# A change to a kernel

A Trainium2 kernel in raw Bass. Each change is traced through the code before it is run; then its result is given, and at the end why.

## The inputs

The reference program's inputs, by name, type and shape:

~~~text
x: float32 [6250, 256]
src: int32 [100000]
dst: int32 [100000]
edge_weight: float32 [100000]
L0_gnn_W_l: float32 [256, 256]
L0_gnn_b_l: float32 [256]
L0_gnn_W_r: float32 [256, 256]
L0_gnn_b_r: float32 [256]
L0_gnn_att: float32 [8, 32]
L0_gnn_bias: float32 [256]
L0_ffn_Wg: float32 [256, 8]
L0_ffn_bg: float32 [8]
L0_ffn_W1: float32 [8, 256, 512]
L0_ffn_b1: float32 [8, 512]
L0_ffn_W2: float32 [8, 512, 256]
L0_ffn_b2: float32 [8, 256]
~~~

## The kernel

This version passes the check below. Parts that the changes do not touch are left out, as marked.

~~~python
from contextlib import ExitStack
import concourse.bass as bass
from concourse import mybir
F32 = mybir.dt.float32
BF16 = mybir.dt.bfloat16
I32 = mybir.dt.int32
U32 = mybir.dt.uint32
ALU = mybir.AluOpType
ACT = mybir.ActivationFunctionType
AX = mybir.AxisListType
P = 128
N, D = 6250, 256
E = 100000
H, C = 8, 32
EXPERTS, HID = 8, 512
KD = D // P
KH = HID // P
SLOPE = 0.2
EPS = 1e-5
NT = 50
NODE_TILES = -(-N // P)
ET = -(-E // P)
EPAD = ET * P
ITEMS = -(-(ET + NODE_TILES - 1) // 64) * 64
QI = -(-ITEMS // P)
BLOCKS = P // H
U = ITEMS // BLOCKS
SCAN = U * P
PAD_DST = NODE_TILES * P - 1
# ... lines 30 to 35 stand in the diff
    def __call__(self, ins, constant=None):
        self.n += 1
        ins.then_inc(self.sem, 1)
        if constant is not None:
            goal = self.eng.to_reg(self.base + self.n)
            self.eng.wait_ge(constant, 1)
            self.eng.wait_ge(self.sem, goal)
            return
        self.eng.wait_ge(self.sem, self.base + self.n)
UN = 4
class Step:
# ... lines 47 to 49 left out
    def ahead(self, by):
        return Step(self.i, self.c + by)
    def slot(self, ring):
        return self.c % ring
    def turn(self, ring):
        return self.i * (UN // ring) + self.c // ring
def wait(eng, sem, value):
    if not (isinstance(value, int) and value <= 0):
        eng.wait_ge(sem, value)
def pipeline(eng, steps, stages):
    most, least = max(a for a, _ in stages), min(a for a, _ in stages)
    def at(i, c):
        for by, stage in stages:
            g = Step(i, c + by)
            if not isinstance(i, int) or 0 <= g.n < steps:
                stage(g)
    turns = (steps - max(most, 0)) // UN
    for c in range(-most, UN):
        at(0, c)
    with eng.Fori(1, turns) as i:
        for c in range(UN):
            at(i, c)
    for c in range(turns * UN, steps - least):
        at(0, c)
def build(nc, x, src, dst, edge_weight, W_l, b_l, W_r, b_r, att, bias, Wg, bg, W1, b1, W2, b2, out):
    with ExitStack() as whole:
        def keep(name, shape, dt=F32):
            return whole.enter_context(nc.sbuf_tensor(name, shape, dt))
        def dram(name, shape, dt=F32):
            return nc.dram_tensor(name, shape, dt, kind="Internal").ap()
        d = dict(
            src=dram("src_tiles", (ET, P), I32), dst=dram("dst_tiles", (ET, P), I32),
            weight=dram("weight_tiles", (ET, P)),
            key=dram("item_keys", (1 + QI * P * P, 1)),
            log_weight=dram("item_log_weights", (QI * P, P)), breaks=dram("item_breaks", (QI * P * P, 1), BF16),
# ... lines 85 to 91 stand in the diff
            iota=keep("iota_row", [P, P]), ones=keep("ones_row", [1, P]),
            X=keep("X", [P, NT, D]),
            slot_of=keep("slot_of", [P, NT, 2], I32), tile_expert=keep("tile_expert", [1, P], I32),
        )
        constants(nc, s)
        with ExitStack() as graph:
            def held(name, shape, dt=F32):
                s[name] = graph.enter_context(nc.sbuf_tensor(name, shape, dt))
            held("jrow", [1, QI * P], I32)
# ... lines 101 to 106 stand in the diff
                s["srcs"] = scope.enter_context(nc.sbuf_tensor("item_src", [P, QI * P], I32))
                schedule(nc, d, s, x, src, dst, edge_weight, W_l, b_l, W_r, b_r, bias)
                s["right"] = scope.enter_context(nc.sbuf_tensor("right_rows", [P, NT, 3, D], BF16))
                project(nc, d, s, W_l, b_l, W_r, b_r, bias)
                scores(nc, d, s, att)
            segment_softmax(nc, d, s)
            held("acc", [P, NT, D + H])
            aggregate(nc, d, s)
            with nc.sbuf_tensor("w1", [P, EXPERTS, KD, HID], F32) as s["w1"], \
                    nc.sbuf_tensor("b1_column", [P, EXPERTS, KH], F32) as s["b1"]:
                route(nc, s, Wg, bg, W1, b1)
                with nc.sbuf_tensor("w2", [P, EXPERTS, KH, D], F32) as s["w2"]:
# ... lines 119 to 121 left out
def constants(nc, s):
    set_, ramp = nc.alloc_semaphore("const_set"), nc.alloc_semaphore("const_ramp")
    with nc.Block() as block:
        @block.gpsimd
        def _(pool):
            nc.gpsimd.memset(s["ident"][:, :], 0.0).then_inc(set_, 1)
            nc.gpsimd.memset(s["identb"][:, :], 0.0).then_inc(set_, 1)
            nc.gpsimd.memset(s["ones"][:, :], 1.0)
            nc.gpsimd.iota(s["iota"][:, :], [[1, P]], base=0, channel_multiplier=0,
                           allow_small_or_imprecise_dtypes=True).then_inc(ramp, 1)
            pool.wait_ge(set_, 2)
            for m in ("ident", "identb"):
                nc.gpsimd.affine_select(out=s[m][:, :], in_=s[m][:, :], compare_op=ALU.not_equal, fill=1.0,
                                        base=0, pattern=[[-1, P]], channel_multiplier=1).then_inc(ramp, 1)
            pool.wait_ge(ramp, 3)
def schedule(nc, d, s, x, src, dst, edge_weight, W_l, b_l, W_r, b_r, bias):
    sem = nc.alloc_semaphore
# ... lines 139 to 146 left out
    stored, row_in, dve, numbered = sem("stored"), sem("row_in"), sem("dve_schedule"), sem("numbered")
    with ExitStack() as scope:
        def sb(name, shape, dt=F32):
            return scope.enter_context(nc.sbuf_tensor(name, shape, dt))
# ... lines 151 to 166 left out
        t_idx, j_idx, base = sb("t_idx", [P, QI], I32), sb("j_idx", [P, QI], I32), sb("base", [P, QI])
# ... lines 168 to 177 left out
        with nc.Block() as block:
            @block.gpsimd
            def _(pool):
                nc.gpsimd.memset(s["X"][:, N // P:NT, :], 0.0).then_inc(cleared, 1)
# ... lines 182 to 186 left out
                nc.gpsimd.iota(number[:, :], [[P, QI]], base=0, channel_multiplier=1,
                               allow_small_or_imprecise_dtypes=True).then_inc(numbered, 1)
                pool.wait_ge(items_done, 1)
                pool.wait_ge(padded, 16 * 6)
                for q in range(QI):
                    for i, (rows, table) in enumerate(((rows_d, "dst"), (rows_s, "src"), (rows_w, "weight"))):
                        nc.gpsimd.indirect_dma_start(
                            out=rows[:, q, :], out_offset=None, in_=d[table][:, :],
                            in_offset=bass.IndirectOffsetOnAxis(ap=t_idx[:, q:q + 1], axis=0),
                        ).then_inc(gathered[i], 16)
            @block.sync
            def _(sp):
# ... lines 199 to 205 left out
                sp.dma_start(d["key"][0:1, :], pad_k[:, :]).then_inc(stored, 16)
# ... lines 207 to 212 left out
                sp.dma_start(d["node_tile"].rearrange("(q p) o -> p (q o)", p=P), j_idx[:, :],
                             allow_slow_non_contiguous=True).then_inc(stored, 16)
                sp.wait_ge(local_done, 2)
                sp.dma_start(d["key"][1:1 + QI * P * P, :].rearrange("(q p e) o -> p q (e o)", p=P, q=QI),
                             key[:, :, :]).then_inc(stored, 16)
                sp.wait_ge(stored, 16 * 3)
# ... lines 219 to 223 left out
                sp.dma_start(d["log_weight"].rearrange("(q p) e -> p q e", p=P), rows_w[:, :, :]).then_inc(stored, 16)
                sp.wait_ge(breaks_done, 1)
                sp.dma_start(d["breaks"].rearrange("(q p e) o -> p q (e o)", p=P, q=QI), breaks[:, :, :]).then_inc(stored, 16)
                sp.wait_ge(stored, 16 * 5)
                sp.wait_ge(row_in, 16)
            @block.tensor
            def _(pe):
                pe.wait_ge(ends_done, 1)
                for a in range(2):
                    for b in range(2):
                        last = nc.tensor.matmul(ps[:, 2 * a + b, 0:half], s["ones"][0:1, :],
                                                offs[0:1, a, b * half:(b + 1) * half], start=True, stop=True)
                last.then_inc(spread, 1)
                for i in range(2 * QI):
                    pe.wait_ge(local_done, 1 if i < QI else 3)
                    if i >= 2:
                        pe.wait_ge(turned_copied, i - 1)
                    from_ = local if i < QI else sf
                    nc.tensor.transpose(pt[:, i % 2, 0:P], from_[:, i % QI, :], s["ident"][:, :]).then_inc(turned, 1)
            @block.scalar
            def _(act):
                full = N // P
                act.wait_ge(padded, 16 * 6)
                act.dma_start(s["X"][:, 0:full, :], x[0:full * P, :].rearrange("(t p) f -> p t f", p=P)).then_inc(s["x_in"], 16)
                act.wait_ge(cleared, 1)
                act.dma_start(s["X"][0:N - full * P, full, :], x[full * P:N, :]).then_inc(s["x_in"], 16)
# ... lines 250 to 255 left out
                for i in range(2 * QI):
                    act.wait_ge(turned, i + 1)
                    to = (s["dl"] if i < QI else s["srcs"])[:, (i % QI) * P:(i % QI + 1) * P]
                    nc.scalar.activation(to, pt[:, i % 2, 0:P], ACT.Copy).then_inc(turned_copied, 1)
# ... lines 260 to 262 left out
            def _(v):
# ... lines 264 to 280 left out
                v.wait_ge(numbered, 1)
# ... lines 282 to 291 left out
                nc.vector.tensor_scalar(j_idx[:, :], jt[:, :], float(NT - 1), None, ALU.min).then_inc(items_done, 1)
# ... lines 293 to 299 left out
                for q in range(QI):
                    last = nc.vector.tensor_scalar(local[:, q, :], df[:, q, :], base[:, q:q + 1], None, ALU.subtract)
                last.then_inc(local_done, 1)
                v.wait_ge(local_done, 1)
                step(nc.vector.tensor_scalar(live[:, :, :], local[:, :, :], 0.0, None, ALU.is_ge))
                step(nc.vector.scalar_tensor_tensor(live[:, :, :], local[:, :, :], float(P), live[:, :, :],
                                                    ALU.is_lt, ALU.mult))
                step(nc.vector.scalar_tensor_tensor(key[:, :, :], df[:, :, :], 1.0, live[:, :, :],
                                                    ALU.add, ALU.mult))
# ... lines 309 to 318 left out
                nc.vector.scalar_tensor_tensor(rows_w[:, :, :], no_weight[:, :, :], -BIG, rows_w[:, :, :],
                                               ALU.mult, ALU.add).then_inc(weights_done, 1)
                v.wait_ge(keys_back, 16)
                step(nc.vector.tensor_tensor(live[:, :, :], with_last[:, :, :], key[:, :, :], ALU.not_equal))
                nc.vector.tensor_scalar(breaks[:, :, :], live[:, :, :], -BIG, None, ALU.mult).then_inc(breaks_done, 1)
# ... lines 324 to 330 left out
def project(nc, d, s, W_l, b_l, W_r, b_r, bias):
    sem = nc.alloc_semaphore
    w_in = s["p_w_in"]
    zero_set, zeroed = sem("zero_set"), sem("zeroed")
# ... lines 335 to 337 left out
    stored = [sem(f"left_stored{i}") for i in range(4)]
    with ExitStack() as scope:
        def sb(name, shape, dt=F32):
            return scope.enter_context(nc.sbuf_tensor(name, shape, dt))
        X = s["X"]
        W, bb, mv, std = s["W"], s["bb"], s["mv"], s["std"]
# ... lines 344 to 350 stand in the diff
        def row(g):
            return X[:, bass.ds(g.n, 1), :].rearrange("p a f -> p (a f)")
        def part(g, c):
            return s["right"][:, bass.ds(g.n, 1), c, :].rearrange("p a f -> p (a f)")
# ... lines 355 to 361 stand in the diff
                    nc.gpsimd.tensor_tensor(row(g), row(g), bb[:, 2 * D:3 * D], ALU.add).then_inc(residual, 1)
# ... lines 363 to 372 stand in the diff
                    clear(g.n)
                pipeline(sp, NT, [(0, store)])
                for t in range(NT, SLOT_TILES // 2):
                    clear(t)
                sp.wait_ge(zeroed, 16 * (SLOT_TILES // 2))
                for k in range(4):
                    sp.wait_ge(stored[k], 16 * len(range(k, NT, 4)))
            @block.vector
            def _(v):
                v.wait_ge(w_in, 80)
                def norm(g):
                    wait(v, turned, g.n - 1)
                    nc.vector.tensor_scalar(xn[:, g.slot(2), :], row(g), mv[:, bass.ds(g.n, 1), 0],
                                            std[:, 2, bass.ds(g.n, 1)], ALU.subtract, ALU.mult).then_inc(normed, 1)
                def add_biases(g):
                    wait(v, projected, g.n + 1)
                    wait(v, stored[g.slot(4)], g.turn(4) * 16)
# ... lines 390 to 403 left out
                pipeline(v, NT, [(2, norm), (0, add_biases), (-1, take_high), (-2, take_middle)])
# ... lines 405 to 421 left out
            def _(pe):
                pe.wait_ge(w_in, 80)
                def turn(g):
                    wait(pe, normed, g.n + 1)
                    wait(pe, turned_copied, g.n - 1)
                    for h in range(KD):
                        last = nc.tensor.transpose(pt[:, g.slot(2), h * P:(h + 1) * P],
                                                   xn[:, g.slot(2), h * P:(h + 1) * P], s["ident"][:, :])
                    last.then_inc(turned, 1)
# ... lines 431 to 438 left out
G = 4
RING = 4
# ... lines 441 to 444 left out
def scores(nc, d, s, att):
    sem = nc.alloc_semaphore
    att_in, att_set = sem("att_in"), sem("att_set")
    listed = sem("listed")
# ... lines 449 to 453 left out
    with ExitStack() as scope:
        def sb(name, shape, dt=F32):
            return scope.enter_context(nc.sbuf_tensor(name, shape, dt))
        def pb(name, shape, dt=F32):
            return scope.enter_context(nc.psum_tensor(name, shape, dt))
        idx = sb("idx", [P, RING, G], I32)
        rows = sb("rows", [P, RING, G, D])
        hots = sb("hots", [P, 2, G, P], BF16)
        hotT = sb("hotT", [P, 2, G, P], BF16)
        S = sb("S", [P, G * D])
# ... lines 464 to 470 left out
        with nc.Block() as block:
            @block.gpsimd
            def _(pool):
                nc.gpsimd.memset(attm[:, :, :], 0.0).then_inc(att_set, 1)
                def gather(g):
                    r = g.slot(RING)
                    goals = ((listed, g.n + 1),
                             (spilled[r], g.turn(RING) * 16),
                             (summed, g.n - (RING - 1)))
                    goals = [(m, v if isinstance(v, int) else pool.to_reg(v)) for m, v in goals]
# ... lines 481 to 483 left out
                    for n in range(G):
                        nc.gpsimd.indirect_dma_start(
                            out=rows[:, r, n, :], out_offset=None, in_=d["left"][:, :],
                            in_offset=bass.IndirectOffsetOnAxis(ap=idx[:, r, n:n + 1], axis=0),
# ... lines 488 to 490 left out
            def _(sp):
                sp.wait_ge(att_set, 1)
                for h in range(H):
                    at = h * C
# ... lines 495 to 497 left out
                def spill(g):
                    r = g.slot(RING)
                    wait(sp, gathered[r], (g.turn(RING) + 1) * (16 * G))
                    sp.dma_start(d["rows"][bass.ds(g.n, 1), :, :].rearrange("a p f -> (a p) f"),
                                 rows[:, r, :, :].rearrange("p g f -> p (g f)")).then_inc(spilled[r], 16)
# ... lines 503 to 506 left out
            def _(v):
# ... lines 508 to 514 left out
                def add_and_leak(g):
                    r = g.slot(RING)
                    wait(v, spread, g.n + 1)
                    wait(v, gathered[r], (g.turn(RING) + 1) * (16 * G))
# ... lines 519 to 524 left out
                    nc.vector.scalar_tensor_tensor(L[:, g.slot(2), :], S[:, :], SLOPE, S[:, :],
                                                   ALU.mult, ALU.max).then_inc(leaked, 1)
                def list_sources(g):
                    r = g.slot(RING)
                    wait(v, gathered[r], g.turn(RING) * (16 * G))
                    nc.vector.tensor_copy(idx[:, r, :], s["srcs"][:, bass.ds(g.n * G, G)]).then_inc(listed, 1)
# ... lines 531 to 548 left out
            def _(pe):
# ... lines 550 to 557 left out
                def spread_rows(g):
# ... lines 559 to 575 left out
                def score(g):
                    wait(pe, turned_copied, g.n + 1)
                    wait(pe, kept, g.n)
                    for n in range(G):
                        for h in range(KD):
                            at = (n * KD + h) * P
# ... lines 582 to 586 left out
def segment_softmax(nc, d, s):
    sem = nc.alloc_semaphore
# ... lines 589 to 595 left out
    with ExitStack() as scope:
        def sb(name, shape, dt=F32):
            return scope.enter_context(nc.sbuf_tensor(name, shape, dt))
        A = sb("m_A", [P, SCAN])
        R = sb("m_R", [P, SCAN + 1])
# ... lines 601 to 603 left out
        rows = sb("m_rows", [1, 8, P])
# ... lines 605 to 607 left out
        with nc.sbuf_tensor("m_breaks", [BLOCKS, SCAN + 1], BF16) as breaks:
# ... lines 609 to 617 left out
        with nc.Block() as block:
            @block.sync
            def _(sp):
                sp.dma_start(breaks[:, 0:SCAN], d["breaks"][0:BLOCKS * SCAN, :]
                             .rearrange("(b e) o -> b (e o)", b=BLOCKS)).then_inc(inputs_in, 16)
                sp.dma_start(breaks[:, SCAN:SCAN + 1], d["breaks"][SCAN:SCAN + (BLOCKS - 1) * SCAN + 1, :][::SCAN, :],
                             allow_slow_non_contiguous=True).then_inc(inputs_in, 16)
                for h in range(H):
                    sp.dma_start(M[h * BLOCKS:(h + 1) * BLOCKS, :], d["log_weight"][0:ITEMS, :]
                                 .rearrange("(b u) e -> b (u e)", b=BLOCKS)).then_inc(logs_in, 16)
                for i, at in enumerate((1, SCAN)):
                    sp.dma_start(end_keys[:, i:i + 1, :].rearrange("a i b -> a (i b)"),
                                 d["key"][at:at + (BLOCKS - 1) * SCAN + 1, :][::SCAN, :].rearrange("b o -> o b"),
                                 allow_slow_non_contiguous=True).then_inc(ends_in, 16)
            @block.vector
            def _(v):
                step = Chain(v, dve)
                nc.vector.tensor_copy(to_heads[:, :].rearrange("p (h b) -> p h b", h=H),
                                      s["identb"][0:BLOCKS, 0:BLOCKS].unsqueeze(1)
                                      .to_broadcast([BLOCKS, H, BLOCKS])).then_inc(spreads, 1)
                def flatten(g):
                    wait(v, turned, g.n - 1)
                    nc.vector.tensor_copy(flat[:, g.slot(2), :].rearrange("p (u h b) -> p u h b", u=BY, h=H),
                                          by_block[:, bass.ds(g.n * BY, BY), :, :]).then_inc(flattened, 1)
# ... lines 642 to 662 left out
                def pass_on(onward):
                    to, from_ = slice(1, BLOCKS), slice(0, BLOCKS - 1)
                    if not onward:
                        to, from_ = from_, to
# ... lines 667 to 671 left out
                    nc.vector.tensor_scalar(rows[:, 3, :], rows[:, 3, :], -BIG, None, ALU.max).then_inc(to_col, 1)
# ... lines 673 to 700 left out
            def _(act):
                def copy_breaks(g):
                    wait(act, turned, g.n + 1)
                    nc.scalar.activation(of_turn(R, g), pb[:, g.slot(2), :], ACT.Copy).then_inc(breaks_copied, 1)
                pipeline(act, turns, [(0, copy_breaks)])
                nc.scalar.preload_act_table_set("natural_log_exp_and_others")
                def exp(g):
                    wait(act, shifted, g.n + 1)
                    nc.scalar.activation(flat[:, g.slot(2), :], flat[:, g.slot(2), :], ACT.Exp).then_inc(expd, 1)
                pipeline(act, turns, [(0, exp)])
            @block.tensor
            def _(pe):
                pe.wait_ge(spreads, 1)
                pe.wait_ge(inputs_in, 32)
                def turn(g):
                    wait(pe, flattened, g.n + 1)
                    wait(pe, scores_copied, g.n - 1)
                    wait(pe, breaks_copied, g.n - 1)
                    nc.tensor.matmul(pb[:, g.slot(2), :], to_heads[:, :], of_turn(breaks, g), start=True, stop=True)
                    for n in range(BY):
                        last = nc.tensor.transpose(pt[:, g.slot(2), n * P:(n + 1) * P],
                                                   flat[:, g.slot(2), n * P:(n + 1) * P], s["ident"][:, :])
                    last.then_inc(turned, 1)
# ... lines 724 to 727 left out
                for r in range(2):
# ... lines 729 to 734 left out
                    nc.tensor.matmul(pr[:, 0:1], rows[0:1, 3, :], s["ones"][0:1, 0:1], start=True, stop=True).then_inc(col, 1)
# ... lines 736 to 743 left out
def aggregate(nc, d, s):
    sem = nc.alloc_semaphore
# ... lines 746 to 748 left out
    summed, added = sem("a_summed"), sem("a_added")
    with ExitStack() as scope:
        def sb(name, shape, dt=F32):
            return scope.enter_context(nc.sbuf_tensor(name, shape, dt))
        rows = sb("a_rows", [P, RING, G, D])
# ... lines 754 to 757 left out
        acc = s["acc"]
        ps = scope.enter_context(nc.psum_tensor("a_ps", [P, 2, G, 512], F32))
        with nc.Block() as block:
            @block.gpsimd
            def _(pool):
                nc.gpsimd.memset(unit[:, :], 1.0).then_inc(cleared, 1)
                def weigh(g):
                    wait(pool, summed, g.n - (RING - 1))
                    wait(pool, loaded[g.slot(RING)], (g.turn(RING) + 1) * 16)
                    for n in range(G):
                        last = nc.gpsimd.tensor_tensor(
                            W[:, g.slot(RING), n, 0:D].rearrange("p (h c) -> p h c", c=C),
                            rows[:, g.slot(RING), n, 0:D].rearrange("p (h c) -> p h c", c=C),
                            s["alpha"][:, bass.ds(g.n * G + n, 1), :].rearrange("p a h -> p (a h)")
                            .unsqueeze(2).to_broadcast([P, H, C]), ALU.mult)
                    last.then_inc(weighted, 1)
                pipeline(pool, GROUPS, [(0, weigh)])
            @block.sync
            def _(sp):
                def load(g):
                    r = g.slot(RING)
                    wait(sp, weighted, g.n - (RING - 1))
                    sp.dma_start(rows[:, r, :, :].rearrange("p g f -> p (g f)"),
                                 d["rows"][bass.ds(g.n, 1), :, :].rearrange("a p f -> (a p) f")).then_inc(loaded[r], 16)
                pipeline(sp, GROUPS, [(0, load)])
# ... lines 783 to 800 left out
            def _(v):
                nc.vector.memset(acc[:, :, :], 0.0).then_inc(added, 2)
                regs = [nc.vector.alloc_register(f"acc_tile{n}") for n in range(UN * G)]
                tiles = []
                def add(n, half):
                    def stage(g):
                        if n == 0 and half == 0:
                            if g.c % UN == 0:
                                tiles[:] = node_tiles(nc.vector, regs, s, g)
                            wait(v, summed, g.n + 1)
                        to = acc[:, bass.ds(tiles[g.c % UN * G + n], 1), cut[half]:cut[half + 1]].rearrange("p a f -> p (a f)")
                        wait(v, added, g.n * (2 * G) + (2 * n + half + 1))
                        nc.vector.tensor_tensor(to, to, ps[:, g.slot(2), n, cut[half]:cut[half + 1]],
                                                ALU.add).then_inc(added, 1)
                    return stage
# ... lines 816 to 819 left out
            def _(pe):
                def sum_(g):
                    wait(pe, weighted, g.n + 1)
                    wait(pe, weights_put, g.n + 1)
                    wait(pe, hot, g.n + 1)
                    wait(pe, added, (g.n - 1) * (2 * G) + 2)
                    for n in range(G):
                        last = nc.tensor.matmul(ps[:, g.slot(2), n, 0:D + H], hots[:, g.slot(RING), n, :],
                                                W[:, g.slot(RING), n, :], start=True, stop=True)
                    last.then_inc(summed, 1)
                pipeline(pe, GROUPS, [(0, sum_)])
def route(nc, s, Wg, bg, W1, b1):
    sem = nc.alloc_semaphore
    measured = sem("r_measured")
    gate_in, dve, inverted, divided, added = sem("r_gate_in"), sem("dve_route"), sem("r_inverted"), sem("r_divided"), sem("r_added")
    sqrt_ready, sqrt_done, listed = sem("r_sqrt_ready"), sem("r_sqrt_done"), sem("r_listed")
# ... lines 836 to 838 left out
    with ExitStack() as scope:
        def sb(name, shape, dt=F32):
            return scope.enter_context(nc.sbuf_tensor(name, shape, dt))
        X, acc = s["X"], s["acc"]
# ... lines 843 to 848 left out
        before, every = sb("r_before", [P, P]), sb("r_every", [P, P])
# ... lines 850 to 856 left out
        both = sb("r_both", [P, NT, EXPERTS])
# ... lines 858 to 860 left out
        slot = sb("r_slot", [P, NT, EXPERTS])
# ... lines 862 to 868 left out
        with nc.Block() as block:
            @block.gpsimd
            def _(pool):
# ... lines 872 to 874 left out
                nc.gpsimd.iota(lane[:, :, :], [[0, NT], [1, EXPERTS]], base=0, channel_multiplier=0,
                               allow_small_or_imprecise_dtypes=True).then_inc(consts, 1)
                nc.gpsimd.iota(token[:, :], [[P, NT]], base=0, channel_multiplier=1,
                               allow_small_or_imprecise_dtypes=True).then_inc(consts, 1)
                pool.wait_ge(consts, 5)
                nc.gpsimd.affine_select(out=before[:, :], in_=before[:, :], compare_op=ALU.is_gt, fill=0.0,
                                        base=0, pattern=[[1, P]], channel_multiplier=-1).then_inc(consts, 1)
                pool.wait_ge(inverted, 1)
                def divide(g):
                    a = acc[:, bass.ds(g.n, 1), 0:D].rearrange("p a (h c) -> p (a h) c", h=H)
                    nc.gpsimd.tensor_tensor(a, a, inv[:, bass.ds(g.n, 1), :].rearrange("p a h -> p (a h)")
                                            .unsqueeze(2).to_broadcast([P, H, C]), ALU.mult).then_inc(divided, 1)
                pipeline(pool, NT, [(0, divide)])
            @block.sync
            def _(sp):
                sp.dma_start(wg[:, :, :], Wg.rearrange("(k p) e -> p k e", p=P)).then_inc(gate_in, 16)
                sp.dma_start(bgb[:, :], bg.partition_broadcast(P)).then_inc(gate_in, 16)
                for e in range(EXPERTS):
                    sp.dma_start(s["b1"][:, e, :], b1[e, :].rearrange("(m p) -> p m", p=P),
                                 allow_slow_non_contiguous=True).then_inc(w_in, 16)
                    sp.dma_start(s["w1"][:, e, :, :], W1[e, :, :].rearrange("(k p) f -> p k f", p=P)).then_inc(w_in, 16)
            @block.vector
            def _(v):
# ... lines 898 to 904 left out
                def add(g):
                    wait(v, divided, g.n + 1)
                    nc.vector.tensor_tensor(row(g), row(g), sums(g), ALU.add).then_inc(added, 1)
                def take_stats(g):
                    wait(v, added, g.n + 1)
                    nc.vector.bn_stats(stats[:, bass.ds(g.n, 1), :].rearrange("p a k -> p (a k)"), row(g)).then_inc(measured, 1)
# ... lines 911 to 913 left out
                def norm(g):
                    wait(v, turned, g.n - 3)
                    wait(v, listed, g.n - 3)
                    nc.vector.tensor_scalar(staged[:, g.slot(4), :], row(g), mv[:, bass.ds(g.n, 1), 0],
                                            std[:, 2, bass.ds(g.n, 1)], ALU.subtract, ALU.mult).then_inc(normed, 1)
# ... lines 919 to 936 left out
                nc.vector.tensor_tensor(both[:, :, :], pick[0][:, :, :], pick[1][:, :, :], ALU.add).then_inc(masked, 1)
# ... lines 938 to 957 left out
                step(nc.vector.tensor_copy(s["slot_of"][:, :, :], slot_f[:, :, :]))
                step(nc.vector.tensor_scalar(expert_f[:, :], s["iota"][0:1, :], tiles_cum[0:1, 0:1], None, ALU.is_ge))
                for e in range(1, EXPERTS - 1):
                    step(nc.vector.scalar_tensor_tensor(expert_f[:, :], s["iota"][0:1, :], tiles_cum[0:1, e:e + 1],
                                                        expert_f[:, :], ALU.is_ge, ALU.add))
                step(nc.vector.tensor_copy(s["tile_expert"][:, :], expert_f[:, :]))
            @block.scalar
            def _(act):
                act.wait_ge(sqrt_ready, 1)
                nc.scalar.activation(std[:, 1, :], std[:, 0, :], ACT.Sqrt).then_inc(sqrt_done, 1)
                def copy_turned(g):
                    wait(act, turned, g.n + 1)
                    wait(act, gated, g.n - 3)
                    nc.scalar.activation(xT[:, g.slot(4), :], pt[:, g.slot(4), 0:KD * P], ACT.Copy).then_inc(turned_copied, 1)
                def keep_normed(g):
                    wait(act, normed, g.n + 1)
                    nc.scalar.activation(acc[:, bass.ds(g.n, 1), 0:D].rearrange("p a f -> p (a f)"),
                                         staged[:, g.slot(4), :], ACT.Copy).then_inc(listed, 1)
                pipeline(act, NT, [(1, keep_normed), (0, copy_turned)])
            @block.tensor
            def _(pe):
                pe.wait_ge(gate_in, 32)
                def turn(g):
                    wait(pe, normed, g.n + 1)
                    wait(pe, turned_copied, g.n - 3)
                    for h in range(KD):
                        last = nc.tensor.transpose(pt[:, g.slot(4), h * P:(h + 1) * P],
                                                   staged[:, g.slot(4), h * P:(h + 1) * P], s["ident"][:, :])
                    last.then_inc(turned, 1)
                def gate(g):
                    wait(pe, turned_copied, g.n + 1)
                    for h in range(KD):
                        last = nc.tensor.matmul(pg[:, bass.ds(g.n, 1), :].rearrange("p a e -> p (a e)"),
# ... lines 991 to 993 left out
                pipeline(pe, NT, [(2, turn), (0, gate)])
                pe.wait_ge(consts, 6)
                pe.wait_ge(masked, 1)
                for a, m in enumerate((before, every)):
                    last = nc.tensor.matmul(pc[:, a, 0:TE], m[:, :], both[:, :, :].rearrange("p t e -> p (t e)"),
                                            start=True, stop=True)
                last.then_inc(counted, 1)
# ... lines 1001 to 1036 stand in the diff
        @block.sync
        def _(sp):
            for e in range(EXPERTS):
                sp.dma_start(s["w2"][:, e, :, :], W2[e, :, :].rearrange("(k p) f -> p k f", p=P)).then_inc(w_in, 16)
def experts(nc, d, s, b2):
    sem = nc.alloc_semaphore
    w_in, w_goal, b2_in = s["w_in"], 16 * 3 * EXPERTS, sem("e_b2_in")
# ... lines 1044 to 1056 stand in the diff
        y = sb("e_y", [P, 4, D])
        pt = scope.enter_context(nc.psum_tensor("e_pt", [P, 2, 512], F32))
        ph = scope.enter_context(nc.psum_tensor("e_ph", [P, 2, 512], F32))
        py = scope.enter_context(nc.psum_tensor("e_py", [P, 2, 512], F32))
        def expert_reader(eng, name, ahead=0):
            regs = [eng.alloc_register(f"{name}{c}") for c in range(UN)]
            first, held = [0], []
            def expert(g):
                if not held or (g.c - ahead) % UN == 0:
                    eng.load(regs, s["tile_expert"][0:1, bass.ds(g.n, UN)])
                    first[0], held[:] = g.c, [eng.snap(r, min_val=0, max_val=EXPERTS - 1) for r in regs]
                return held[g.c - first[0]]
            return expert
        with nc.Block() as block:
            @block.sync
            def _(sp):
                sp.dma_start(b2b[:, :, :], b2.rearrange("e f -> (e f)").partition_broadcast(P)
                             .rearrange("p (e f) -> p e f", e=EXPERTS)).then_inc(b2_in, 16)
# ... lines 1075 to 1088 stand in the diff
                v.wait_ge(b2_in, 16)
                v.wait_ge(w_in, w_goal)
                def place(g):
                    e = next_expert(g)
                    wait(v, up, g.n - 1)
                    nc.vector.tensor_copy(w1_own[:, g.slot(2), :, :],
                                          w1[:, bass.ds(e, 1), :, :].rearrange("p a k f -> p (a k) f")
                                          ).then_inc(placed, 1)
                def copy_turned(g):
                    wait(v, turned, g.n + 1)
                    wait(v, up, g.n - 1)
                    nc.vector.tensor_copy(xT[:, g.slot(2), :], pt[:, g.slot(2), 0:D]).then_inc(turned_copied, 1)
                def add_b2(g):
                    r = g.slot(4)
# ... lines 1103 to 1108 stand in the diff
                pipeline(v, SLOT_TILES, [(2, copy_turned), (2, place), (0, add_b2)])
            @block.scalar
            def _(act):
                expert = expert_reader(nc.scalar, "b1_expert")
                act.wait_ge(w_in, w_goal)
                def gelu(g):
                    e = expert(g)
                    wait(act, up, g.n + 1)
                    wait(act, down, g.n - 1)
                    for m in range(KH):
                        last = nc.scalar.activation(hT[:, g.slot(2), m * P:(m + 1) * P], ph[:, g.slot(2), m * P:(m + 1) * P],
                                                    ACT.Gelu, bias=b1[:, bass.ds(e, 1), m])
                    last.then_inc(gelued, 1)
                pipeline(act, SLOT_TILES, [(0, gelu)])
            @block.tensor
            def _(pe):
                expert = expert_reader(nc.tensor, "w2_expert")
                def turn(g):
                    wait(pe, loaded[g.slot(4)], (g.turn(4) + 1) * 16)
                    wait(pe, turned_copied, g.n - 1)
                    for k in range(KD):
                        last = nc.tensor.transpose(pt[:, g.slot(2), k * P:(k + 1) * P],
                                                   x[:, g.slot(4), k * P:(k + 1) * P], s["ident"][:, :])
                    last.then_inc(turned, 1)
                def layer1(g):
                    wait(pe, turned_copied, g.n + 1)
                    wait(pe, placed, g.n + 1)
# ... lines 1136 to 1143 left out
                def layer2(g):
                    e = expert(g)
                    wait(pe, gelued, g.n + 1)
                    wait(pe, done, g.n - 1)
                    for m in range(KH):
                        last = nc.tensor.matmul(py[:, g.slot(2), 0:D], hT[:, g.slot(2), m * P:(m + 1) * P],
                                                w2[:, bass.ds(e, 1), m, :].rearrange("p a f -> p (a f)"),
                                                start=(m == 0), stop=(m == KH - 1))
                    last.then_inc(down, 1)
                pe.wait_ge(w_in, w_goal)
# ... lines 1154 to 1208 stand in the diff
    import numpy as np
    import concourse.bacc as bacc
    from concourse.bass_utils import run_bass_kernel_spmd
    nc = bacc.Bacc("TRN2", target_bir_lowering=False, num_devices=1)
    arrays, args = {}, []
# ... lines 1214 to 1217 left out
    args.append(nc.dram_tensor("out", (N, D), F32, kind="ExternalOutput").ap())
    build(nc, *args)
    return run_bass_kernel_spmd(nc, [arrays], core_ids=[0]).results[0]["out"]
~~~

## The check

Each version is built for the chip and then run in the instruction-level simulator with its race detector on. The run must end, and the outputs must be finite and agree with the reference within bounds. A version can fail by a data race, a semaphore race, a deadlock, NaN or inf, wrong values, a read of memory that it has not written, or a refusal by the build. The simulator fills memory that was never written with NaN and refuses most reads of bytes that still belong to an earlier tile. The race detector takes semaphore waits and drains, with what follows from them, as order. Queue order serves between TensorE's matmuls and transposes, except in the row-tile case below; on another engine it does not order a compute instruction's write after an earlier compute instruction's read, whatever the distance. It also counts as data races, when nothing orders them, two engines on one PSUM bank and 32-partition quadrant, reads included; two matmuls from different row tiles of one tiling mode into one bank and quadrant; and two Pool instructions in which different Q7 cores both read or both write the same 16 partitions, the cores being counted from each operand's start partition. A wait on an engine's compute instruction covers its earlier compute instructions. Most reads of SBUF or PSUM bytes last written under another tensor's name are refused, padding included.

## Change 1, to the kernel above

~~~diff
--- before.py
+++ after.py
@@ -30,6 +30,8 @@
 BIG = 1e30
 SLOT_TILES = -(-((2 * N + EXPERTS * (P - 1)) // P) // 4) * 4
 TINY_WEIGHT = 1e-19
+DX = D + 4
+NOWHERE = 2 * NT * P
 class Chain:
     def __init__(self, eng, sem, base=0):
         self.eng, self.sem, self.base, self.n = eng, sem, base, 0
@@ -85,7 +87,8 @@
             node_tile=dram("item_node_tile", (QI * P, 1), I32),
             left=dram("left_rows", (NT * P, D)),
             rows=dram("item_rows", (ITEMS // 4, P, 4 * D)),
-            slots_in=dram("slots_in", (SLOT_TILES * P, D)), slots_out=dram("slots_out", (SLOT_TILES * P, D)),
+            slots_in=dram("slots_in", (SLOT_TILES * P, DX)),
+            results=dram("results", (NOWHERE + 2 * P, D)),
         )
         s = dict(
             ident=keep("ident", [P, P]), identb=keep("identb", [P, P], BF16),
@@ -101,6 +104,8 @@
             held("dl", [P, QI * P])
             with nc.sbuf_tensor("p_W", [P, KD, 2 * D], F32) as s["W"], nc.sbuf_tensor("p_b", [P, 3 * D], F32) as s["bb"], \
                     nc.sbuf_tensor("p_mv", [P, NT, 2], F32) as s["mv"], nc.sbuf_tensor("p_std", [P, 3, NT], F32) as s["std"]:
+                pass
+            with nc.sbuf_tensor("s_rows", [P, 4, 2, DX], F32) as s["spread_rows"]:
                 pass
             held("alpha", [P, ITEMS, H])
             with ExitStack() as scope:
@@ -344,7 +349,7 @@
         xn = sb("p_xn", [P, 2, D])
         xT = sb("p_xT", [P, 2, KD * P])
         y = sb("p_y", [P, 4, 2 * D])
-        zero = sb("p_zero", [P, 2 * D])
+        zero = sb("p_zero", [P, 2, DX])
         r1, r2 = sb("p_r1", [P, 2, D]), sb("p_r2", [P, 2, D])
         pt = scope.enter_context(nc.psum_tensor("p_pt", [P, 2, 512], F32))
         py = scope.enter_context(nc.psum_tensor("p_py", [P, 2, 512], F32))
@@ -355,7 +360,9 @@
         with nc.Block() as block:
             @block.gpsimd
             def _(pool):
-                nc.gpsimd.memset(zero[:, :], 0.0).then_inc(zero_set, 1)
+                nc.gpsimd.memset(zero[:, :, 0:D], 0.0).then_inc(zero_set, 1)
+                nc.gpsimd.iota(zero[:, :, D:DX], [[1, 2], [0, DX - D]], base=NOWHERE, channel_multiplier=2,
+                               allow_small_or_imprecise_dtypes=True).then_inc(zero_set, 1)
                 pool.wait_ge(w_in, 80)
                 def add_bias(g):
                     wait(pool, normed, g.n + 1)
@@ -363,10 +370,10 @@
                 pipeline(pool, NT, [(0, add_bias)])
             @block.sync
             def _(sp):
-                sp.wait_ge(zero_set, 1)
+                sp.wait_ge(zero_set, 2)
                 def clear(t):
                     sp.dma_start(d["slots_in"][bass.ds(t * (2 * P), 2 * P), :].rearrange("(p a) f -> p (a f)", a=2),
-                                 zero[:, :]).then_inc(zeroed, 16)
+                                 zero[:, :, :].rearrange("p a f -> p (a f)")).then_inc(zeroed, 16)
                 def store(g):
                     wait(sp, biased, g.n + 1)
                     sp.dma_start(d["left"][bass.ds(g.n * P, P), :], y[:, g.slot(4), 0:D]).then_inc(stored[g.slot(4)], 16)
@@ -1001,36 +1008,42 @@
 def spread_tokens(nc, d, s, W2):
     sem = nc.alloc_semaphore
     w_in = s["w_in"]
-    copied, indexed, first = sem("s_copied"), sem("s_indexed"), sem("s_first")
+    rows = s["spread_rows"]
+    copied, placed, first = sem("s_copied"), sem("s_placed"), sem("s_first")
     sent = [sem(f"s_sent{i}") for i in range(4)]
     last_tile = NODE_TILES - 1
     rest = N - last_tile * P
-    with nc.sbuf_tensor("s_word", [P, 1], F32) as word, nc.sbuf_tensor("s_rows", [P, 4, D], F32) as rows, nc.sbuf_tensor("s_idx", [P, 4, 2], I32) as idx, \
+    with nc.sbuf_tensor("s_word", [P, 1], F32) as word, nc.sbuf_tensor("s_idx", [P, 4, 2], I32) as idx, nc.sbuf_tensor("s_place", [P, NT, 2], F32) as place, \
             nc.Block() as block:
         @block.gpsimd
         def _(pool):
+            nc.gpsimd.iota(place[:, :, :], [[P, NT], [NT * P, 2]], base=0, channel_multiplier=1,
+                           allow_small_or_imprecise_dtypes=True).then_inc(placed, 1)
             nc.gpsimd.memset(word[:, :], 0.0).then_inc(first, 1)
             def send(g, parts=P):
                 r = g.slot(4)
-                goals = [(m, v if isinstance(v, int) else pool.to_reg(v)) for m, v in ((copied, 2 * g.n + 2),)]
+                goals = [(m, v if isinstance(v, int) else pool.to_reg(v)) for m, v in ((copied, 3 * g.n + 3),)]
                 pool.wait_ge(first, 1)
                 for m, v in goals:
                     wait(pool, m, v)
                 for k in range(2):
                     nc.gpsimd.indirect_dma_start(
                         out=d["slots_in"][:, :], out_offset=bass.IndirectOffsetOnAxis(ap=idx[0:parts, r, k:k + 1], axis=0),
-                        in_=rows[0:parts, r, :], in_offset=None).then_inc(sent[r], 16)
+                        in_=rows[0:parts, r, k, :], in_offset=None).then_inc(sent[r], 16)
             pipeline(pool, last_tile, [(0, send)])
             send(Step(0, last_tile), rest)
             for r in range(4):
                 pool.wait_ge(sent[r], 32 * len(range(r, NODE_TILES, 4)))
         @block.vector
         def _(v):
+            v.wait_ge(placed, 1)
             def copy(g):
                 r = g.slot(4)
                 wait(v, sent[r], g.turn(4) * 32)
-                nc.vector.tensor_copy(rows[:, r, :], s["acc"][:, bass.ds(g.n, 1), 0:D]
-                                      .rearrange("p a f -> p (a f)")).then_inc(copied, 1)
+                nc.vector.tensor_copy(rows[:, r, :, 0:D], s["acc"][:, bass.ds(g.n, 1), 0:D]
+                                      .to_broadcast([P, 2, D])).then_inc(copied, 1)
+                nc.vector.tensor_copy(rows[:, r, :, D:DX], place[:, bass.ds(g.n, 1), :].rearrange("p a k -> p (a k)")
+                                      .unsqueeze(2).to_broadcast([P, 2, DX - D])).then_inc(copied, 1)
                 nc.vector.tensor_copy(idx[:, r, :], s["slot_of"][:, bass.ds(g.n, 1), :]
                                       .rearrange("p a k -> p (a k)")).then_inc(copied, 1)
             pipeline(v, NODE_TILES, [(0, copy)])
@@ -1044,13 +1057,16 @@
     loaded = [sem(f"e_loaded{i}") for i in range(4)]
     stored = [sem(f"e_stored{i}") for i in range(4)]
     turned, turned_copied, placed, up = sem("e_turned"), sem("e_turned_copied"), sem("e_placed"), sem("e_up")
+    taken, started = sem("e_taken"), sem("e_started")
     gelued, down, done = sem("e_gelued"), sem("e_down"), sem("e_done")
     with ExitStack() as scope:
         def sb(name, shape, dt=F32):
             return scope.enter_context(nc.sbuf_tensor(name, shape, dt))
         w1, w2, b1 = s["w1"], s["w2"], s["b1"]
         b2b = sb("e_b2", [P, EXPERTS, D])
-        x = sb("e_x", [P, 4, D])
+        x = sb("e_x", [P, 4, DX])
+        goes_to = sb("e_goes_to", [P, 4, 1], I32)
+        word = sb("e_word", [P, 1])
         xT = sb("e_xT", [P, 2, D])
         w1_own = sb("e_w1_own", [P, 2, KD, HID])
         hT = sb("e_hT", [P, 2, HID])
@@ -1075,14 +1091,24 @@
                 def load(g):
                     r = g.slot(4)
                     wait(sp, turned, g.n - 3)
+                    wait(sp, taken, g.n - 3)
                     sp.dma_start(x[:, r, :], d["slots_in"][bass.ds(g.n * P, P), :]).then_inc(loaded[r], 16)
-                def store(g):
+                pipeline(sp, SLOT_TILES, [(4, load)])
+            @block.gpsimd
+            def _(pool):
+                nc.gpsimd.memset(word[:, :], 0.0).then_inc(started, 1)
+                def send(g):
                     r = g.slot(4)
-                    wait(sp, done, g.n + 1)
-                    sp.dma_start(d["slots_out"][bass.ds(g.n * P, P), :], y[:, r, :]).then_inc(stored[r], 16)
-                pipeline(sp, SLOT_TILES, [(4, load), (-1, store)])
+                    goals = [(m, g.n + 1 if isinstance(g.n, int) else pool.to_reg(g.n + 1)) for m in (taken, done)]
+                    pool.wait_ge(started, 1)
+                    for m, v in goals:
+                        wait(pool, m, v)
+                    nc.gpsimd.indirect_dma_start(
+                        out=d["results"][:, :], out_offset=bass.IndirectOffsetOnAxis(ap=goes_to[:, r, 0:1], axis=0),
+                        in_=y[:, r, :], in_offset=None).then_inc(stored[r], 16)
+                pipeline(pool, SLOT_TILES, [(0, send)])
                 for r in range(4):
-                    sp.wait_ge(stored[r], 16 * (SLOT_TILES // 4))
+                    pool.wait_ge(stored[r], 16 * (SLOT_TILES // 4))
             @block.vector
             def _(v):
                 expert, next_expert = expert_reader(nc.vector, "b2_expert"), expert_reader(nc.vector, "w1_expert", 2)
@@ -1103,6 +1129,7 @@
                     e = expert(g)
                     wait(v, down, g.n + 1)
                     wait(v, stored[r], g.turn(4) * 16)
+                    nc.vector.tensor_copy(goes_to[:, r, :], x[:, r, D:D + 1]).then_inc(taken, 1)
                     nc.vector.tensor_tensor(y[:, r, :], py[:, g.slot(2), 0:D],
                                             b2b[:, bass.ds(e, 1), :].rearrange("p a f -> p (a f)"),
                                             ALU.add).then_inc(done, 1)
@@ -1154,55 +1181,35 @@
                 pipeline(pe, SLOT_TILES, [(2, turn), (1, layer1), (0, layer2)])
 def combine(nc, d, s, out):
     sem = nc.alloc_semaphore
-    started = sem("c_started")
-    listed, first, added = sem("c_listed"), sem("c_first"), sem("c_added")
-    fetched = [sem(f"c_fetched{i}") for i in range(4)]
-    stored = sem("c_stored")
-    last_tile = NODE_TILES - 1
-    rest = N - last_tile * P
-    with nc.sbuf_tensor("c_rows", [P, 4, 2, D], F32) as rows, nc.sbuf_tensor("c_idx", [P, 4, 2], I32) as idx, \
-            nc.sbuf_tensor("c_sum", [P, 2, D], F32) as both, nc.sbuf_tensor("c_word", [P, 1], F32) as word, \
-            nc.Block() as block:
-        @block.gpsimd
-        def _(pool):
-            def fetch(g):
-                r = g.slot(4)
-                goals = [(m, v if isinstance(v, int) else pool.to_reg(v))
-                         for m, v in ((listed, g.n + 1), (added, g.n - 3))]
-                pool.wait_ge(started, 1)
-                for m, v in goals:
-                    wait(pool, m, v)
+    by = 8
+    full = N // P
+    rest = N - full * P
+    chunks = [(P, t, min(by, full - t)) for t in range(0, full, by)] + [(rest, full, 1)] * (rest > 0)
+    fetched = [sem(f"c_fetched{i}") for i in range(len(chunks))]
+    first, added, stored = sem("c_first"), sem("c_added"), sem("c_stored")
+    with nc.sbuf_tensor("c_rows", [P, 2, NODE_TILES, D], F32) as rows, nc.Block() as block:
+        @block.sync
+        def _(sp):
+            for i, (parts, t, n) in enumerate(chunks):
                 for k in range(2):
-                    nc.gpsimd.indirect_dma_start(
-                        out=rows[:, r, k, :], out_offset=None, in_=d["slots_out"][:, :],
-                        in_offset=bass.IndirectOffsetOnAxis(ap=idx[:, r, k:k + 1], axis=0)).then_inc(fetched[r], 16)
-            nc.gpsimd.memset(word[:, :], 0.0).then_inc(started, 1)
-            pipeline(pool, NODE_TILES, [(0, fetch)])
+                    at = (k * NT + t) * P
+                    sp.dma_start(rows[0:parts, k, t:t + n, :], d["results"][at:at + parts * n, :]
+                                 .rearrange("(t p) f -> p t f", p=parts)).then_inc(fetched[i], 16)
         @block.vector
         def _(v):
-            def list_slots(g):
-                wait(v, fetched[g.slot(4)], g.turn(4) * 32)
-                nc.vector.tensor_copy(idx[:, g.slot(4), :], s["slot_of"][:, bass.ds(g.n, 1), :]
-                                      .rearrange("p a k -> p (a k)")).then_inc(listed, 1)
-            def add(g):
-                r = g.slot(4)
-                xi = s["X"][:, bass.ds(g.n, 1), :].rearrange("p a f -> p (a f)")
-                wait(v, fetched[r], (g.turn(4) + 1) * 32)
-                wait(v, added, g.n - 1)
-                nc.vector.tensor_tensor(both[:, g.slot(2), :], rows[:, r, 0, :], rows[:, r, 1, :], ALU.add).then_inc(first, 1)
-                wait(v, first, g.n + 1)
-                nc.vector.tensor_tensor(xi, xi, both[:, g.slot(2), :], ALU.add).then_inc(added, 1)
-            pipeline(v, NODE_TILES, [(4, list_slots), (0, add)])
-        @block.sync
-        def _(sp):
-            by = 8
-            for t in range(0, last_tile, by):
-                sp.wait_ge(added, t + by)
-                sp.dma_start(out[t * P:(t + by) * P, :].rearrange("(t p) f -> p t f", p=P),
-                             s["X"][:, t:t + by, :]).then_inc(stored, 16)
-            sp.wait_ge(added, NODE_TILES)
-            sp.dma_start(out[last_tile * P:N, :], s["X"][0:rest, last_tile, :]).then_inc(stored, 16)
-            sp.wait_ge(stored, 16 * (last_tile // by + 1))
+            for i, (parts, t, n) in enumerate(chunks):
+                to = s["X"][0:parts, t:t + n, :]
+                v.wait_ge(fetched[i], 32)
+                nc.vector.tensor_tensor(to, to, rows[0:parts, 0, t:t + n, :], ALU.add).then_inc(first, 1)
+                v.wait_ge(first, i + 1)
+                nc.vector.tensor_tensor(to, to, rows[0:parts, 1, t:t + n, :], ALU.add).then_inc(added, 1)
+        @block.scalar
+        def _(act):
+            for i, (parts, t, n) in enumerate(chunks):
+                act.wait_ge(added, i + 1)
+                act.dma_start(out[t * P:t * P + parts * n, :].rearrange("(t p) f -> p t f", p=parts),
+                              s["X"][0:parts, t:t + n, :]).then_inc(stored, 16)
+            act.wait_ge(stored, 16 * len(chunks))
 _INS = ["x", "src", "dst", "edge_weight", "L0_gnn_W_l", "L0_gnn_b_l", "L0_gnn_W_r", "L0_gnn_b_r", "L0_gnn_att",
         "L0_gnn_bias", "L0_ffn_Wg", "L0_ffn_bg", "L0_ffn_W1", "L0_ffn_b1", "L0_ffn_W2", "L0_ffn_b2"]
 def kernel(**inputs):
~~~

### Trace

1. Hunks in order.
   - New constants `DX = D + 4`, `NOWHERE = 2 * NT * P`.
   - DRAM `slots_in` widens to DX columns, and `slots_out` gives way to `results`.
   - `s_rows` is entered and left before `alpha`.
   - `zero` becomes [P, 2, DX], with an added iota; `zero_set` counts to 2.
   - `spread_tokens` gets `place`, a third `copied` increment and rows per k.
   - `experts` gets `goes_to`, `word`, `taken`, `started`, and a Pool scatter in place of the SP store.
   - `combine` is rewritten with plain DMAs on SP, two adds on Vector and the output DMAs on the scalar queue.

2. Numbers. NODE_TILES is 49, N // P is 48 and the last tile has 106 rows. NOWHERE is 12800, and `results` has 13056 rows. SLOT_TILES is (12500 + 1016) // 128 = 105, rounded up to 108. ET is 782, ITEMS 832, QI 7.

3. Is the marker in `zero` complete and exact? The memset writes columns 0:D of both halves, and the iota writes D:DX with 12800 + 2p + a, at most 13055, exact in fp32. Both Pool operands start at partition 0, so each core keeps its own 16 partitions, and the bytes differ. `sp.wait_ge(zero_set, 2)` covers both. `clear(t)` writes slot row 256t + 2p + a, so the marker equals 12800 + (slot row mod 256). Within one 128-row tile the 128 markers are distinct, and all lie inside `results`.

4. Does `s_rows` collide with live data? It takes 4*2*260*4 = 8320 bytes, is released, and `alpha` (832*8*4 = 26624 bytes) is allocated next, so the two can share bytes. The last printed use of `alpha` is `weigh` in `aggregate`, before `spread_tokens`. Vector writes columns 0:D and D:DX of both k under the name s_rows before each send reads them. Bytes are always written first under the right name, so the reuse holds.

5. Spread counts. `copy(0)` increments `copied` to 3, and `send(0)` waits for 3*0 + 3. Trip 24 needs 75, and trip 48 needs 147 = 3*49. A slot of `rows` is rewritten after `wait(v, sent[r], g.turn(4) * 32)`: for g = 4 that is 32, the two scatters of g = 0. `place` is waited for through `placed`. The value is p + 128t + 6400k, the row where `combine` later reads. The last send takes 106 partitions, so no nonexistent token is scattered. The broadcast copy [P, 1, D] to [P, 2, D] is an ordinary Vector read. Order and contents agree.

6. Expert input ring. `load(g)` now waits for `turned` and `taken` at g - 3. For g = 4 that is taken >= 1, given by `add_b2(0)` when it has read x[:, 0, D:D+1]. That copy follows `wait(v, down, g.n + 1)`. TensorE reaches `down` after `turn(g)`, which waited for the full `loaded`, so the marker column has landed.

7. Does the added wait close a cycle? At tensor step i, `turn(i+2)` needs load(i+2), hence taken(i-2). `add_b2(i-2)` needs layer2(i-2), issued two steps earlier. Vector issues `copy_turned(i)` before `add_b2(i-2)`; that needs turn(i), in tensor step i-2 before layer2(i-2), and load(i) needs only taken(i-4). Nothing circles back.

8. Scatter ring in SBUF. `send(g)` waits for `taken` and `done` at g + 1. `add_b2(4)` waits for stored[0] >= 16 before rewriting `goes_to[:, 0, :]` and `y[:, 0, :]`. The last turn is g = 104..107, and the final wait is 16*27. The SBUF operands are covered.

9. DRAM side of the same scatter: are two sends to `results` that name the same row ordered? Token rows are unique, but padding rows carry 12800 + (slot row mod 256), so tiles g and g + 2 carry the same markers at the same lanes. At most 105 tiles can hold tokens, so tiles 105, 106 and 107 are wholly padding on any routing. Tile 105 covers slot rows 13440..13567, which are 128..255 mod 256: rows 12928..13055. Tile 107 covers 13696..13823, again 128..255: the same 128 rows.

10. What stands between send(105) and send(107)? Pool waits for done >= 108 and taken >= 108. `add_b2(107)` waits for stored[3] >= 26*16, which is send(103). `add_b2(106)` and `add_b2(105)` wait for sends 102 and 101. No wait before send(107) requires stored[1] for send(105); that final value is waited for only after the pipeline. Slots 1 and 3 have separate semaphores. The Trainium skill's DMA page says two DMAs are not ordered by sharing an engine or queue, and that the completion semaphore is the ordering available. Thus two writes of rows 12928..13055 stay unordered. That those rows are never read does not change the overlap. Token scatters into `slots_in` give no such repeat, since each token has its own slot.

11. `combine`. Chunks are six of 8 tiles and one of (106, 48, 1). `fetched[i]` reaches 32 only from both of its DMAs. The second add waits for `first` at i + 1, and the output waits for `added` at i + 1. Final value of `stored` is 16*7. Rows read are 0..6249 and 6400..12649, all written by token scatters completed before the Pool block's final waits. `c_rows` is 2*49*1024 = 100352 bytes. X and the small kept tensors take about 54 KB, so it fits if the scopes of w1, w2 and acc have ended; the unprinted call site decides that.

12. Space elsewhere. `spread_tokens` drops its 4096-byte scoped rows and adds 400. `zero` grows by 32 bytes, and `e_x` with its small neighbours by under 200. Growth is small.

13. Weighing. Synchronisation in SBUF, the ring counts, the marker values and the summation all close. What remains is the discard area: 256 rows for up to four scatters in flight, with tiles 105 and 107 certain to name the same rows without an intervening wait. Whether the detector resolves scattered rows is not printed, but by the stated rule these are unordered writes to the same DRAM. The forecast is a data race on `results`.

Verdict before the run: it fails with a data race (chance of passing: 33 in 100).

### Result

The version failed with a data race.

~~~text
RaceCondition: Single-core race (core 0)
WRITE(results) without proper synchronization with prior op WRITE(results) that updates e_stored3 to 400, but this WRITE only waited on e_stored3 >= 384. Both are SDMA packets (numbered per (queue, engine) ring, over the whole run, in the order their producers registered them): prior is packet #1050 on SWDGE queue 0 (qPoolDynamic) engine 14; current is packet #1052 on SWDGE queue 0 (qPoolDynamic) engine 14: same ring (engine 14), but no packet from #1050 up to (not including) #1052 carries DMB or WB, and a bit on the later packet itself orders nothing before it. Remedy: DMB or WB on the earlie [cut]
Prior Instruction I-6437 :  PL DMACopy out=[dt.float32@results_set:[[256, 13056], [1, 256]]] in=[dt.float32@e_y_set+768:[[1024, 128], [1, 256]], dt.int32@e_goes_to_set+3:[[4, 128], [1, 1]], R[Pool_last_index_6435]] queue=qPoolDynamic mode=Copy oob_is_err=True cce_op=AluOpType.bypass single_packet=False ant_dge_precooked=False  update:S[e_stored3]+=16
Current Instruction I-6421 :  PL DMACopy out=[dt.float32@results_set:[[256, 13056], [1, 256]]] in=[dt.float32@e_y_set+256:[[1024, 128], [1, 256]], dt.int32@e_goes_to_set+1:[[4, 128], [1, 1]], R[Pool_last_index_6419]] queue=qPoolDynamic mode=Copy oob_is_err=True cce_op=AluOpType.bypass single_packet=False ant_dge_precooked=False  update:S[e_stored1]+=16
~~~

## Trying a fix

Step 10 found it. Here `e_stored3` 400 is send(99); the current slot 1 instruction is send(101), and 384 is only send(95), from `add_b2(99)`. A repair can order sends two apart; a Pool wait does so without resizing the marker or discard area.

~~~diff
--- before.py
+++ after.py
@@ -1100,5 +1100,8 @@
                 def send(g):
                     r = g.slot(4)
-                    goals = [(m, g.n + 1 if isinstance(g.n, int) else pool.to_reg(g.n + 1)) for m in (taken, done)]
+                    before = g.ahead(-2)
+                    goals = ((taken, g.n + 1), (done, g.n + 1),
+                             (stored[before.slot(4)], (before.turn(4) + 1) * 16))
+                    goals = [(m, v if isinstance(v, int) else pool.to_reg(v)) for m, v in goals]
                     pool.wait_ge(started, 1)
                     for m, v in goals:
~~~

Send(101) now waits for `stored[3]` at 400, all of send(99). Sends one or three apart have different marker parity, and sends four apart are ordered through `add_b2`. For g = 0 and 1 the goal is 0 and is skipped; in the loop `turn` gives i - 1 for those columns, as needed. The wait closes no cycle. One more Pool register per unrolled send and a hidden fault in `combine` remain as modest risks. Chance of passing: 86 in 100.

The patched version passed the check.

The run confirms that the added wait on `stored` for send g - 2 orders every pair of sends whose markers repeat, and that no hidden fault fails the check; the patched version was not run on a chip. It cures the fault. What keeps sends one apart from meeting is not the parity of a marker: even tiles carry markers 12800..12927 and odd tiles 12928..13055. The price is overlap: at most two sends are in flight where the ring allowed four. The other place to mend is the marker and `results`, with 512 discard rows in place of 256, so that only sends four apart, which `add_b2` already orders, would repeat a marker (not run).

## Why change 1 failed

The deciding rule is that a write after an earlier write is not ordered within one ring, nor anything across engines. The Trainium skill's DMA page agrees that one engine and queue do not order two DMAs; the completion semaphore does.

Before the change, each tile's store went to its own 128 rows of `slots_out`, so stores in flight together never overlapped.

On a chip the output would not suffer, by the code: `combine` reads only rows 0..6249 and 6400..12649 (not run).

The trace in hindsight. The forecast was right. Steps 9 and 10 decided it, and both hold. The trace worked the pair 105 and 107, certain on any routing; the message reports the same fault earlier, at 99 and 101. Step 13's doubt, whether scattered rows are resolved, is settled in effect: a checker taking the whole of `results` would have objected to the first adjacent sends, and the patched version, which leaves adjacent sends unordered, passed. Step 4, on the last use of `alpha`, and step 11, on space, rested partly on left-out lines; the pass of the patched version bears both out.

To carry over. When a change scatters padding rows to a shared discard area, compare the destinations of all scatters that the ring lets be in flight together; a wait only on a slot's own completion semaphore does not order its scatter after those of the other slots still in flight.
